# A change to a kernel

A Trainium2 kernel in Tile. Each change is traced through the code before it is run; then its result is given, and at the end why.

## The inputs

The reference program's inputs, by name, type and shape:

~~~text
x: float32 [3125, 128]
src: int32 [103125]
dst: int32 [103125]
edge_attr_4: float32 [103125, 4]
edge_weight: float32 [103125]
L0_gnn_W1: float32 [128, 128]
L0_gnn_as1: float32 [4, 32]
L0_gnn_ad1: float32 [4, 32]
L0_gnn_b1: float32 [128]
L0_gnn_W2: float32 [128, 128]
L0_gnn_as2: float32 [4, 32]
L0_gnn_ad2: float32 [4, 32]
L0_gnn_b2: float32 [128]
L0_gnn_W3: float32 [128, 512]
L0_gnn_as3: float32 [4, 128]
L0_gnn_ad3: float32 [4, 128]
L0_gnn_b3: float32 [128]
L1_gnn_w1: float32 [128, 512]
L1_gnn_b1: float32 [512]
L1_gnn_w2: float32 [512, 128]
L1_gnn_b2: float32 [128]
L1_gnn_gamma: float32 [128]
L1_gnn_beta: float32 [128]
L2_gnn_Wk: float32 [6, 128, 128]
L2_gnn_bk: float32 [6, 128]
L2_gnn_bias: float32 [128]
L3_gnn_W_edge: float32 [4, 128, 128]
L3_gnn_b_edge: float32 [4, 128]
L3_gnn_W_ih: float32 [384, 128]
L3_gnn_W_hh: float32 [384, 128]
L3_gnn_b_ih: float32 [384]
L3_gnn_b_hh: float32 [384]
~~~

## The kernel

This version passes the check below. Parts that the changes do not touch are left out, as marked.

~~~python
import math
from collections import defaultdict, deque
from contextlib import ExitStack
import concourse.bass as bass
import concourse.tile as tile
from concourse import mybir
from concourse._compat import with_exitstack
F32 = mybir.dt.float32
BF16 = mybir.dt.bfloat16
F16 = mybir.dt.float16
F32R = mybir.dt.float32r
FP8 = mybir.dt.float8e4
# ... lines 13 to 16 left out
OP = mybir.AluOpType
AX = mybir.AxisListType
PSUM = bass.MemoryType.PSUM
DRAM = bass.MemoryType.DRAM
N = 3125
E = 103125
P = 128
NT = 25
NP = NT * P
# ... lines 26 to 31 left out
CW = 448
QB = 16
QG = 8
NC7 = 7
NE = N + N % 2
CS = [min(CW, NE - c * CW) for c in range(NC7)]
# ... lines 38 to 43 left out
class Plan:
    def __init__(self):
        self.todo, self.now = defaultdict(list), -10 ** 6
    def at(self, step, fn):
        self.todo[max(step, self.now + 0.01)].append(fn)
    def stages(self, gen, step, gap=1):
        def go(t):
            if next(gen, self) is not self:
                self.at(t + gap, lambda: go(t + gap))
        self.at(step, lambda: go(step))
    def run(self, step):
        self.now = step
# ... lines 56 to 59 left out
        self.now = step
# ... lines 61 to 64 left out
class Gnn:
# ... lines 66 to 68 left out
    def consts(self):
        nc, tc = self.nc, self.tc
        self.dp = self.ctx.enter_context(tc.tile_pool(name="dram", bufs=1, space=DRAM))
        cp = self.cp = self.ctx.enter_context(tc.tile_pool(name="consts", bufs=1))
# ... lines 73 to 99 left out
        self.xT = cp.tile([P, NP], F32, name="xT")
# ... lines 101 to 112 left out
        V = nc.vector
# ... lines 114 to 148 left out
        V.tensor_scalar(lo, si, 127, None, op0=OP.bitwise_and)
        nc.scalar.activation(rb[:, :, 0], lo, AF.Copy, bias=1.0)
        hi = ep.tile([P, W], I32, name="hi")
        V.tensor_scalar(hi, si, 7, None, op0=OP.logical_shift_right)
# ... lines 153 to 165 left out
        V.tensor_tensor(sel, m01, m23, op=OP.is_ge)
        V.tensor_scalar(s1, s1, 15.0, 1.0, op0=OP.mult, op1=OP.add)
        V.tensor_scalar(s3, s3, 3840.0, 256.0, op0=OP.mult, op1=OP.add)
        V.tensor_tensor(s1, s1, sel, op=OP.mult)
        V.scalar_tensor_tensor(s3, sel, 0.5, s3, op0=OP.is_lt, op1=OP.mult)
# ... lines 171 to 178 left out
    def build_pools(self, ctx):
        tc = self.tc
        self.bp = ctx.enter_context(tc.tile_pool(name="build", bufs=2))
        self.bps = ctx.enter_context(tc.tile_pool(name="buildp", bufs=2, space=PSUM))
    def first(self, t):
        nc, V = self.nc, self.nc.vector
# ... lines 185 to 199 left out
        nc, V = self.nc, self.nc.vector
# ... lines 201 to 221 left out
        V = self.nc.vector
# ... lines 223 to 237 left out
    def dense(self, t, qa):
# ... lines 239 to 249 left out
        pv = ps[:, :, 0:50 * QG].rearrange("p d (k a g) -> p d k a g", k=2, a=NT)
# ... lines 251 to 269 left out
    def build(self, plan, first, rate):
# ... lines 271 to 275 left out
        for t in range(NT):
# ... lines 277 to 285 left out
            else:
                s = rate * (t - first)
                plan.stages(self.first(t), int(s) - 16, 4)
                plan.stages(self.keys(t), int(s) - 6, 3)
                for k, qa in enumerate(self.groups(t)):
                    sk = int(s + k * rate * QG / SL)
                    if qa % QB == 0:
                        plan.at(sk - 1, lambda t=t, qa=qa: self.onehots(t, qa))
                    plan.at(sk, lambda t=t, qa=qa: self.dense(t, qa))
    def load_x(self, lp, pp):
# ... lines 296 to 298 left out
        nb = N // P
        nc.scalar.dma_start(xn[:, 0:nb], x[0:nb * P].rearrange("(t p) f -> p t f", p=P))
        r = N - nb * P
        nc.scalar.dma_start(xn[0:r, nb], x[nb * P:N])
        nc.scalar.dma_start(xn[r:P, nb], x[0:P - r])
        for t0 in range(0, NT, 4):
            k = min(4, NT - t0)
            ps = pp.tile([P, 4, P], F32, name="pt", bufs=2)
            for t in range(k):
                nc.tensor.transpose(ps[:, t], xn[:, t0 + t], self.identf)
            nc.scalar.activation(self.xT[:, t0 * P:(t0 + k) * P], ps[:, :k].rearrange("p t f -> p (t f)"),
                                 AF.Copy)
    def segs(self, c):
        lo, hi = c * CW, c * CW + CS[c]
        o = []
        while lo < hi:
            t, p0 = divmod(lo, P)
            n = min(P - p0, hi - lo)
            o.append((lo - c * CW, t, p0, n))
# ... lines 318 to 323 left out
    def gat_consts(self):
# ... lines 325 to 328 left out
        nc.vector.memset(self.bad, 0.0)
        self.mean1 = self.cp.tile([P, P], F32, name="mean1")
# ... lines 331 to 336 stand in the diff
            nc.scalar.dma_start(self.cols[nm], self.i[nm].rearrange("(p o) -> p o", o=1))
    def logit_weights(self, lp, wp):
        nc, V = self.nc, self.nc.vector
        self.W, self.wuv, self.uv = {}, {}, {}
        for L in (1, 2, 3):
            C = P if L == 3 else 32
            D = 4 * C
            w = self.W[L] = wp.tile([P, D], F32, name=f"W{L}")
            nc.sync.dma_start(w, self.i[f"L0_gnn_W{L}"])
            self.wuv[L] = wp.tile([P, 8], F32, name=f"wuv{L}")
            self.uv[L] = wp.tile([P, NT, 8], F32, name=f"uv{L}")
            for k, nm in enumerate(("as", "ad")):
                tmp = lp.tile([P, 512], F32, name="tmp", bufs=6)[:, 0:D]
                self.bcast(None, self.i[f"L0_gnn_{nm}{L}"], D, nm, tmp)
                V.tensor_tensor(tmp, w, tmp, op=OP.mult)
                V.tensor_reduce(self.wuv[L][:, 4 * k:4 * k + 4], tmp.rearrange("p (h c) -> p h c", h=4),
                                axis=AX.X, op=OP.add)
        self.level(self.W[3].rearrange("p (h c) -> p h c", h=4), 4, wp.tile([P, 4], F32, name="m3"))
    def level(self, w, n, m):
        V = self.nc.vector
        V.tensor_reduce(m, w, axis=AX.X, op=OP.add)
        V.tensor_scalar(m, m, 1.0 / P, None, op0=OP.mult)
        V.tensor_tensor(w, w, m[:, :, None].to_broadcast([P, n, P]), op=OP.subtract)
    def logit_tiles(self, L, hT, t0, t1):
        nc = self.nc
        for a in range(t0, t1, 8):
            k = min(8, t1 - a)
            pu = self.bank()[:, 0:8 * k]
            for t in range(k):
                nc.tensor.matmul(pu[:, 8 * t:8 * t + 8], hT[:, (a + t) * P:(a + t + 1) * P], self.wuv[L],
                                 start=True, stop=True)
            nc.scalar.activation(self.uv[L][:, a:a + k].rearrange("p t k -> p (t k)"), pu, AF.Copy)
    def halves(self, pool, src, name, bufs=1):
        V = self.nc.vector
# ... lines 371 to 376 left out
        V.tensor_tensor(lo, src, hi.bitcast(F32), op=OP.subtract)
        return hr, lo
    def logits(self, L, gp, pool_js):
        nc, V = self.nc, self.nc.vector
        uv = self.uv[L]
# ... lines 382 to 385 left out
        pt = self.bank()[:8, :P]
        nc.tensor.matmul(pt, mm, self.identf, start=True, stop=True)
        m1 = gp.tile([8, 1], F32, name="m1")
        V.tensor_reduce(m1, pt, axis=AX.X, op=OP.max)
        dg = gp.tile([8, 8], F32, name="dg8")
        V.tensor_scalar(dg, self.identf[:8, :8], m1, None, op0=OP.mult)
        pb = self.bank()[:, 0:8]
# ... lines 393 to 397 left out
        V.tensor_reduce(self.bad[:, L:L + 1], ru, axis=AX.X, op=OP.max)
# ... lines 399 to 401 left out
        b = lambda k: um[:, None, k:k + 4].to_broadcast([P, NT, 4])
        e = gp.tile([P, NT, 4], F32, name="e")
        V.tensor_tensor(e, uv[:, :, 4:8], b(8), op=OP.max)
        V.tensor_tensor(e, e, b(4), op=OP.min)
        V.tensor_tensor(e, e, b(0), op=OP.add)
# ... lines 407 to 411 left out
        V.tensor_tensor(d, d, b(8), op=OP.add)
        cj = gp.tile([P, NT, 4], F32, name="cj")
        nc.scalar.activation(cj, d, AF.Exp, scale=-0.8)
        pj = gp.tile([P, NT, 4], F32, name="pj")
        nc.scalar.activation(pj, d, AF.Exp)
        for j in pool_js:
            nc.scalar.activation(pj[:, j], d[:, j], AF.Exp, scale=0.2)
        return pj, cj, d, et
    def wins(self, c):
        n = CS[c]
# ... lines 422 to 424 left out
    def cast(self, pd, c, r, rows, h=0):
        m_ = rows.stop - rows.start
        for k, (o, l0, m) in enumerate(self.wins(c)):
            for q in range(len(r)):
# ... lines 429 to 435 stand in the diff
        pj, cj, dj, et = self.logits(L, gp, pool_js)
        td = []
        for k in range(2):
            pt = self.bank()
# ... lines 440 to 443 left out
            td.append(self.dp.tile([4, NP], F32, name=f"td{L}{k}"))
# ... lines 445 to 448 left out
        order = [(c, h) for c in range(NC7) for h in range(4)]
        es, tps, tss = {}, {}, {}
        def products(js):
            per = 512 // D
            for a in range(0, len(js), per):
                jj = js[a:a + per]
                k = len(jj)
                ps = self.bank()
                for q, j in enumerate(jj):
                    nc.tensor.matmul(ps[:, q * D:(q + 1) * D], h_[:, j * P:(j + 1) * P], self.W[L],
                                     start=True, stop=True)
                V.tensor_tensor(xp[:, jj[0]:jj[0] + k], ps[:, :k * D].rearrange("p (j h c) -> p j h c", j=k, h=4),
                                pj[:, jj[0]:jj[0] + k, :, None].to_broadcast([P, k, 4, C]), op=OP.mult)
# ... lines 462 to 468 stand in the diff
            tps[c, h] = nb.get("p", pp).tile([P, 512], F32, name="tp", bufs=2)
            nc.scalar.activation(tps[c, h][:, :CS[c]], tss[c, h][0][:, :CS[c]], AF.Copy)
        def exps(x, g):
            while g >= NG:
                x, g = x + 1, g - NG
            if x < len(order):
                c, h = order[x]
                n = CS[c]
                for j in groups[g]:
                    if j in pool_js:
# ... lines 479 to 484 stand in the diff
            products(groups[g])
        before()
        for k in range(-24, 0):
            plan.run(k)
        for g in range(nb["a"]):
            exps(0, g)
        start()
        for x, (c, h) in enumerate(order):
            n, lo = CS[c], c * CW
            tp = tps.pop((c, h))
            py = pp.tile([P, 512], F32, name="py", bufs=nb["y"])
            S = pp.tile([P, 512], F32, name="pS", bufs=nb["s"]) if L < 3 else None
            if x + 1 < len(order):
                plan.at(x * NG, lambda x=x: load(*order[x + 1]))
                plan.at(x * NG + 3, lambda x=x: rows(*order[x + 1]))
            for g, js in enumerate(groups):
                items = plan.items(x * NG + g)
# ... lines 502 to 508 stand in the diff
                        w[q] = gp.tile([P, CW], F32, name="wd", bufs=nb["w"])[:, :n]
                        V.scalar_tensor_tensor(w[q], tp[:, :n], cj[:, j, h:h + 1],
                                               self.A8[c][:, j, :n], op0=OP.max, op1=OP.mult)
                if x == 0 and g + ahead < NG:
                    products(groups[g + ahead])
# ... lines 514 to 516 left out
                for q, j in enumerate(js):
                    if L == 3:
# ... lines 519 to 522 left out
                if len(js) > 1:
                    for fn in items[half:]:
                        fn()
                for q, j in enumerate(js):
                    if L < 3:
                        qs = (q + 1) % 4
                        nc.tensor.matmul(S[32 * qs:32 * qs + 32, :n], pj[:, j, h:h + 1].to_broadcast([P, 32]),
                                         w[q], start=(g == 0), stop=(j + 4 >= NT))
                if len(js) == 1:
                    for fn in items[half:]:
                        fn()
            if nb["d"] < 0:
                heads(c, h, py, S)
            else:
                plan.at((x + 1) * NG + nb["d"], lambda c=c, h=h, py=py, S=S: heads(c, h, py, S))
            if h == 3:
                chunk(c, (x + 1) * NG + nb["d"])
        return len(order) * NG
    def recips(self, c, sd, gp):
        nc, V = self.nc, self.nc.vector
        n, nq = CS[c], sd.shape[0]
        m = 16
        k = 4 * n // m
        sq = gp.tile([P, nq, 16], F32, name="sq4", bufs=2)
        nc.sync.dma_start(sq[:k, :, :m], sd[:, 0:4 * n].rearrange("q (k m) -> k q m", m=m))
        yield
        yield
        su = sq[:k, 0, :m]
        if nq > 1:
            su = gp.tile([P, 16], F32, name="su4")[:k, :m]
            V.tensor_reduce(su, sq[:k, :, :m].rearrange("p q m -> p m q"), axis=AX.X, op=OP.add)
        V.reciprocal(su, su)
        rd = self.dp.tile([1, 4 * CW], F32, name=f"rd{nq}", bufs=2)
# ... lines 556 to 562 stand in the diff
            n = CS[c]
            if h == 0:
                parts["y"] = gp.tile([P, 4, CW], F32, name="y4")
# ... lines 566 to 569 left out
            if c < NC7 - 1:
                nc.sync.dma_start(parts["d"][:, h * n:h * n + n], s1[0:P:32, :n])
            else:
                if h == 0:
                    parts["s"] = self.bank()
                nc.tensor.matmul(parts["s"][32 * h:32 * h + 32, :n], self.o8.to_broadcast([P, 32]), s1[:, :n],
                                 start=True, stop=True)
        def tail(c):
            n, lo = CS[c], c * CW
            y4 = parts["y"]
            last = c == NC7 - 1
            r = gp.tile([P, CW], F32, name="rb")
            o = gp.tile([P, CW], F32, name="ysb")
            if last:
                V.reciprocal(r[:, :n], parts["s"][:, :n])
            else:
                gen = self.recips(c, parts["d"], gp)
            pc = self.bank()
            for h in range(4):
                nc.tensor.matmul(pc[32 * h:32 * h + 32, :n], self.quads, y4[:, h, :n], start=True, stop=True)
            yield
            if last:
                V.tensor_tensor(o[:, :n], pc[:, :n], r[:, :n], op=OP.mult)
            else:
                nc.scalar.activation(o[:, :n], pc[:, :n], AF.Copy)
                rd = yield from gen
                for h in range(4):
                    nc.sync.dma_start(r[32 * h:32 * h + 32, :n], rd[0:1, h * n:h * n + n].to_broadcast([32, n]))
                yield
                V.tensor_tensor(o[:, :n], o[:, :n], r[:, :n], op=OP.mult)
            yield
            nc.scalar.activation(h_[:, lo:lo + n], o[:, :n], AF.Relu, bias=self.cols[f"L0_gnn_b{L}"])
            if last:
# ... lines 603 to 611 stand in the diff
        V.tensor_scalar(less, self.identf, -1.0 / P, None, op0=OP.add)
        V.tensor_scalar(fill, self.identf, 0.25, None, op0=OP.mult)
        V.tensor_scalar(fill[:, P - 1:P], fill[:, P - 1:P], -0.25, None, op0=OP.add)
        def heads(c, h, py, S):
            n = CS[c]
            if h == 0:
                ys[c] = self.dp.tile([1, 4 * CW], F32, name="sd1", bufs=2), []
            ys[c][1].append(sp.tile([P, CW], F32, name="ysb", bufs=6))
            nc.scalar.activation(ys[c][1][h][:, :n], py[:, :n], AF.Copy)
            if c < NC7 - 1:
                nc.sync.dma_start(ys[c][0][:, h * n:h * n + n], ys[c][1][h][P - 1:P, :n])
            else:
                plan.stages(scaled(c, h, ys[c][1]), plan.now + 1)
        def scaled(c, h, y):
            n, nw = CS[c], len(self.wins(c))
            pv = self.bank()
            for k, (o, l0, m) in enumerate(self.wins(c)):
                nc.tensor.matmul(pv[:, k:k + 1], y[h][:, o:o + P], self.identf[:, P - 1:P], start=True, stop=True)
            v = sp.tile([P, nw, 1], F32, name="nr", bufs=2)
            V.reciprocal(v[:, :, 0], pv[:, 0:nw])
            vh = self.halves(sp, v, "vr", 2)
            yield
            pR = self.bank()
            self.cast(pR, c, vh, slice(0, P))
            yh = y[h][:, :n]
            V.tensor_tensor(yh, yh, pR[:, :n], op=OP.mult)
            if h:
                V.tensor_tensor(y[0][:, :n], y[0][:, :n], yh, op=OP.add)
        def tail(c):
            n, lo = CS[c], c * CW
            sd, y = ys.pop(c)
            x = sp.tile([P, CW], F32, name="xc")[:, :n]
            nc.sync.dma_start(x, x_[:, lo:lo + n])
            last = c == NC7 - 1
            rd = None if last else (yield from self.recips(c, sd, sp))
            r = []
            def row(h):
                r.append(sp.tile([P, CW], F32, name="rb", bufs=2)[:, :n])
                nc.sync.dma_start(r[h], rd[0:1, h * n:h * n + n].to_broadcast([P, n]))
            V.tensor_scalar(x, x, self.cols["L0_gnn_b3"], None, op0=OP.add)
            z = y[0][:, :n]
            if last:
                yield
                yield
            else:
                row(0)
                row(1)
                yield
                for h in range(4):
                    V.tensor_tensor(y[h][:, :n], y[h][:, :n], r[h], op=OP.mult)
                    if h < 2:
                        row(h + 2)
                    if h:
                        V.tensor_tensor(z, z, y[h][:, :n], op=OP.add)
                        yield
            pz = self.bank()
            nc.tensor.matmul(pz[:, :n], less, x, start=True, stop=False)
            nc.tensor.matmul(pz[:, :n], fill, z, start=False, stop=True)
            yield
            nc.scalar.activation(x, pz[:, :n], AF.Copy)
            pR = yield from self.rstd(c, x, sp)
# ... lines 673 to 683 stand in the diff
        for k, (o, l0, m) in enumerate(self.wins(c)):
            nc.tensor.matmul(pv[:, k:k + 1], sq[:, o:o + P], self.mean1[:, 0:1], start=True, stop=True)
        v = gp.tile([P, 3, nw, 1], F32, name="nv", bufs=4)
        V.tensor_scalar(v[:, 0, :, 0], pv[:, 0:nw], 1e-5, None, op0=OP.add)
        nc.gpsimd.tensor_tensor(v[:, 1, :, 0], v[:, 0, :, 0], self.mhalf.to_broadcast([P, nw]), op=OP.pow)
        yield
        V.tensor_tensor(v[:, 2], v[:, 1], v[:, 1], op=OP.mult)
        V.scalar_tensor_tensor(v[:, 2], v[:, 2], -0.5, v[:, 0], op0=OP.mult, op1=OP.mult)
        V.scalar_tensor_tensor(v[:, 2], v[:, 2], 1.5, v[:, 1], op0=OP.add, op1=OP.mult)
        vh = self.halves(gp, v[:, 2], "vh", 4)
        yield
# ... lines 695 to 709 stand in the diff
        self.nc.sync.dma_start(t, ap.rearrange("(k p) -> p k", p=P))
        return t
    def index(self, gp):
        nc, V = self.nc, self.nc.vector
# ... lines 714 to 735 left out
        for x in (ix, ty):
            ps = self.bank()
# ... lines 738 to 744 left out
    def degrees(self, gp, pp):
        nc, V = self.nc, self.nc.vector
        B, W, M = 13, EC + 1, 65
        si = lambda c, m: self.i["src"]
        mw = gp.tile([P, 13], F32, name="mw")
        pd = pp.tile([P, 512], F32, name="deg")
        sec = lambda ap, c, m: ap[0:P * EC].rearrange("(p c) -> p c", c=EC)[:, c:c + m]
        for k, c0 in enumerate(range(0, W, M)):
# ... lines 753 to 756 left out
            for t, nm in ((si, "src"), (w, "edge_weight")):
                ap = self.i[nm]
# ... lines 759 to 764 left out
            two = lambda ap: ap[:, 0:m, None].to_broadcast([P, m, 2])
# ... lines 766 to 799 left out
        V.tensor_reduce(mx, deg, axis=AX.X, op=OP.max)
# ... lines 801 to 814 left out
        V.tensor_tensor(deg, deg, self.sw, op=OP.subtract)
        V.tensor_scalar(deg, deg, iv, None, op0=OP.mult)
# ... lines 817 to 824 left out
        nc, V = self.nc, self.nc.vector
# ... lines 826 to 836 left out
    def late(self, left, mid, adj, small, pp, tps, tpp, plan, k0):
        nc, tc, V, i = self.nc, self.tc, self.nc.vector, self.i
        act = nc.scalar.activation
        TS = 512.0
        xT = self.xT
        now = [k0]
        self.bank = lambda: pp.tile([P, 512], F32, name="bk", bufs=3)
        acc = lambda: pp.tile([P, 512], F32, name="py", bufs=2)
# ... lines 845 to 867 left out
        flat = hl[0].rearrange("p j t k o -> p (j t k o)")
        cols = lambda a, m: flat.bitcast(F32)[:, a * P:(a + m) * P].rearrange("p (k o) -> p k o", o=P)
        wl, wk, wt, wm, wq = cols(0, 10), cols(10, 6), cols(16, 10), cols(26, 10), cols(36, 4)
# ... lines 871 to 927 left out
        def lanes(t0):
            m = min(4, NT - t0)
            ps = tpp.tile([P, 4, P], F32, name="tp", bufs=2)
            for t in range(m):
                nc.tensor.transpose(ps[:, t], xT[:, (t0 + t) * P:(t0 + t + 1) * P], self.identf)
# ... lines 933 to 935 left out
        def sums(c, pu, js):
            for j in js:
                for k in range(2):
                    nc.tensor.matmul(pu[:, :CS[c]], lx[:, k, j], self.A8[c][:, j, :CS[c]],
# ... lines 940 to 944 left out
        tabs = [self.dp.tile([NP * 4, 2 * P], F16, name=f"tab{k}") for k in range(2)]
        tp = [tpp, 2]
        def keep(c, h, gp):
            n, lo = CS[c], c * CW
# ... lines 949 to 952 left out
            if c == NC7 - 1:
                for b in (hhi, hlo):
                    act(b[:, NE:NP], b.bitcast(F32)[:, 0:NP - NE], AF.Copy)
        def trans(c, s, gp):
# ... lines 957 to 960 left out
            for t in [t for t in range(NT) if c in ct(t) and ct(t) <= kept[s]]:
                ps = tp[0].tile([P, 512], F32, name="tp", bufs=tp[1])
                ts = slice(t * P, t * P + P)
                for q, (a, b) in enumerate(((hhi, wh), (hhi, wo), (hlo, wh))):
                    nc.tensor.matmul(ps, a[:, ts], b[:, 0:4].rearrange("p t o -> p (t o)"),
# ... lines 966 to 971 left out
                def todo(t=t, ts=ts, tb=tb):
                    V.tensor_tensor(d[:, t, :, 1], tb, d[:, t, :, 0], op=OP.subtract)
                    nc.sync.dma_start(tabs[s % 2].rearrange("(n t) o -> n (t o)", t=4)[ts],
# ... lines 975 to 977 left out
            if todo:
                todo()
# ... lines 980 to 985 stand in the diff
            u = gp.tile([P, CW], F32, name="u")
            V.scalar_tensor_tensor(u[:, :n], pu[:, :n], 1.0 / 1024, x, op0=OP.mult, op1=OP.subtract)
            yield
            pz = tpp.tile([P, 512], F32, name="deg")
            hid = []
            for k in range(5):
                if k < 4:
                    ps = self.bank()
                    nc.tensor.matmul(ps[:, :n], w1[:, k], u[:, :n], start=True, stop=True)
                    hid.append(gp.tile([P, CW], F32, name="hid", bufs=2)[:, :n])
                    act(hid[k], ps[:, :n], AF.Relu, bias=b1[:, k:k + 1])
# ... lines 997 to 999 left out
            z = gp.tile([P, CW], F32, name="z", bufs=2)[:, :n]
            V.scalar_tensor_tensor(z, pz[:, :n], b2, x, op0=OP.add, op1=OP.add)
# ... lines 1002 to 1012 stand in the diff
            nc.tensor.matmul(pa[:, :n], wab[:, 0], x, start=True, stop=True)
# ... lines 1014 to 1021 stand in the diff
        pu = acc()
        full = (NC7 - 1) * CW // P
# ... lines 1024 to 1029 left out
        while plan.todo:
            step()
        small.close()
        gm = mid.enter_context(tc.tile_pool(name="mid", bufs=1))
# ... lines 1034 to 1036 left out
        plan.stages(dense(0, pu, gm), now[0])
        for c in range(1, NC7):
# ... lines 1039 to 1041 left out
            plan.stages(dense(c, pu, gm), now[0])
        adj.close()
        right = small.enter_context(tc.tile_pool(name="gated", bufs=1, side="right"))
        JG = 5
        runs = []
        for s in range(4):
            cs = [c for c in range(NC7) if c * CW < G0[s]]
            if G0[s] % CW:
                cs.insert(2, cs.pop())
            js = range(0, NT, JG)
            cj = [(c, j) for c in cs[:2] for j in js[:-1]] + [(c, js[-1]) for c in cs[:2]]
            cj += [(c, j) for c in cs[2:] for j in js]
            runs += [(s, c, min(-(-CS[c] // SL), (G0[s] - c * CW) // SL), j) for c, j in cj]
        ats, aks = {}, {}
        def load(q):
            if q < len(runs):
                s, c, nh, j0 = runs[q]
                ats[q] = right.tile([P, 7, JG, SL], U16, name="at1", bufs=3)
                nc.sync.dma_start(ats[q][:, :nh], self.AT[c, :, :nh, j0:j0 + JG, :])
        def split(q):
            if q < len(runs):
                nh = runs[q][2]
                at = ats.pop(q)
                lo = right.tile([P, 7, JG, SL], U16, name="at0", bufs=2)
                V.tensor_scalar(lo[:, :nh], at[:, :nh], 0x0f0f, None, op0=OP.bitwise_and)
                V.tensor_scalar(at[:, :nh], at[:, :nh], 4, 0x0f0f, op0=OP.logical_shift_right, op1=OP.bitwise_and)
                aks[q] = [a.bitcast(FP8).rearrange("p h j (q b) -> p h j q b", b=2) for a in (lo, at)]
# ... lines 1069 to 1075 left out
        def gated(s, c, pa, gp):
            n, lo = CS[c], c * CW
# ... lines 1078 to 1084 left out
            a_, h_ = (ah, al), (hhi[:, lo:lo + n], hlo[:, lo:lo + n])
            if s == 3:
                spare.append(spare.pop(0))
                room = spare[-1]
            g = []
            for k in range(2):
                ps = self.bank()
                product(ps, 7 + k, h_, n, True, False)
                product(ps, 4 + k, a_, n, False, True)
                g.append(gp.tile([P, CW], F32, name=f"s{k}")[:, :n] if s < 3 else room[:, k, :n])
                act(g[k], ps[:, :n], AF.Sigmoid, bias=brz[:, k:k + 1])
                yield
            r, z = g
            pn, pi = self.bank(), self.bank()
            product(pn, 9, h_, n, True, True)
            product(pi, 6, a_, n, True, True)
            V.scalar_tensor_tensor(r, pn[:, :n], bh[:, 2:3], r, op0=OP.add, op1=OP.mult)
# ... lines 1102 to 1108 stand in the diff
            V.tensor_tensor(r, h_[0].bitcast(F32), nn, op=OP.subtract)
            V.tensor_tensor(r, r, h_[1].bitcast(F32), op=OP.add)
            yield
            V.tensor_tensor(r, r, z, op=OP.mult)
            V.tensor_tensor(r, r, nn, op=OP.add)
            keep(c, r, gp)
            yield
            yield
# ... lines 1117 to 1126 stand in the diff
            V.tensor_tensor(nn, nn, xT[:, lo:lo + n], op=OP.add)
            yield
# ... lines 1129 to 1135 stand in the diff
                ob = gp.tile([P, P], F32, name="o", bufs=2)
                act(ob, ps[:, :P], AF.Copy)
                m = min(m, N - (lo + o + l0))
                nc.sync.dma_start(self.out[lo + o + l0:lo + o + l0 + m], ob[l0:l0 + m])
                yield
        idx, dk = self.idx, self.dk
        self.hit = right.tile([P, KG], F32, name="hit")
        iod = right.tile([P, SW], BF16, name="iod")
        nc.gpsimd.iota(iod, pattern=[[1, SW]], base=0, channel_multiplier=0, allow_small_or_imprecise_dtypes=True)
        zz = right.tile([P, P], F16, name="zz")
# ... lines 1146 to 1154 left out
        for s in range(4):
            for c in range(NC7):
                lo, hi = c * CW, c * CW + CS[c]
                left[s, c] = {("e", k) for q, k in queue if q == s and max(spans[k][0], G0[s], lo) <
                              min(spans[k][1], hi)}
                if lo < G0[s]:
                    left[s, c].add("d")
        got, pgs, at = [], {}, [0, 0.0]
        B = 12
        def place(s, c):
            if (s, c) not in pgs:
                if left[s, c] == {"d"}:
                    pgs[s, c] = acc()
                else:
                    pgs[s, c] = tp[0].tile([P, 512], F32, name="pg", bufs=2)
                    nc.tensor.matmul(pgs[s, c][:, :CS[c]], zz, hl[s % 2][:, 0].rearrange("p t k o -> p (t k o)")[:, 0:CS[c]],
                                     start=True, stop=False, skip_group_check=True)
            return pgs[s, c]
        def ready(s, c, x):
            left[s, c].discard(x)
            if not left[s, c]:
                gates.append(gated(s, c, pgs.pop((s, c)), right))
        def feed(rate):
            at[1] += rate
            while at[1] >= 1:
# ... lines 1180 to 1182 left out
                    at[1] = min(at[1], 1.0)
                if got and (len(got) == B or not more):
                    take(*got.pop(0))
                if more:
                    s, k = queue[at[0]]
                    g = right.tile([P, 2, P], F16, name="g", bufs=B)
                    nc.gpsimd.indirect_dma_start(
                        out=g.rearrange("p k o -> p (k o)"), out_offset=None,
                        in_=tabs[s % 2],
                        in_offset=bass.IndirectOffsetOnAxis(ap=idx[:, k:k + 1], axis=0))
                    lo, hi, l0 = spans[k]
                    oh = right.tile([P, SW], U8, name="oh", bufs=B)
                    V.tensor_scalar(oh[:, :hi - lo], iod[:, lo - l0:hi - l0], dk[:, k:k + 1], 0.0, op0=OP.is_equal,
                                    op1=OP.add, accum_out=self.hit[:, k:k + 1])
                    got.append((s, k, g, oh))
                    at[0] += 1
        def take(s, k, g, oh):
            lo, hi, l0 = spans[k]
            lo = max(lo, G0[s])
            for c in range(lo // CW, (hi - 1) // CW + 1):
                a, b = max(lo, c * CW), min(hi, c * CW + CS[c])
                pg = place(s, c)
                for q in range(2):
                    nc.tensor.matmul(pg[:, a - c * CW:b - c * CW], g[:, q], oh.bitcast(FP8)[:, a - spans[k][0]:b - spans[k][0]],
# ... lines 1207 to 1213 left out
        for q, (s, c, nh, j0) in enumerate(runs):
# ... lines 1215 to 1217 left out
            for j in range(j0, j0 + JG, m):
# ... lines 1219 to 1226 left out
                if len(hl) < 2 and len(ended) == NC7:
                    mid.close()
                    hl.append(mid.enter_context(tc.tile_pool(name="hl1p", bufs=1)).tile(
                        [P, NT, 4, 2, P], F16, name="hl1"))
                    tps.close()
                    tp[:] = [tps.enter_context(tc.tile_pool(name="gatedp", bufs=1, space=PSUM)), 1]
# ... lines 1233 to 1235 left out
        while plan.todo or gates or moves or got or at[0] < len(queue):
            feed(RT * max(step(), 1.5))
        if "xT" in self.dbg:
            nc.sync.dma_start(self.dbg["xT"][:, 0:N], xT[:, 0:N])
    def verdict(self, gp):
        nc, V = self.nc, self.nc.vector
# ... lines 1242 to 1265 left out
    def general(self):
        nc, tc, V, i = self.nc, self.tc, self.nc.vector, self.i
        G = nc.gpsimd
        B = EP
        IO = bass.IndirectOffsetOnAxis
        with ExitStack() as cx:
            cp = cx.enter_context(tc.tile_pool(name="gc", bufs=1))
            wp = cx.enter_context(tc.tile_pool(name="gw", bufs=1))
            pp = cx.enter_context(tc.tile_pool(name="gps", bufs=1, space=PSUM))
            dp = cx.enter_context(tc.tile_pool(name="gd", bufs=1, space=DRAM))
# ... lines 1276 to 1281 left out
            spare = cp.tile([B, 1], F32, name="spare")
# ... lines 1283 to 1297 left out
            def pt(name):
                return pp.tile([P, 512], F32, name="gp_" + name)
# ... lines 1300 to 1353 left out
            def norm(z, name):
                k = tl([B, 5], "n_k")
                d = tl([B, P], name)
                q = tl([B, P], "n_q")
                V.tensor_reduce(k[:, 0:1], z, axis=AX.X, op=OP.add)
                V.tensor_scalar(k[:, 0:1], k[:, 0:1], 1.0 / P, None, op0=OP.mult)
                V.tensor_scalar(d, z, k[:, 0:1], None, op0=OP.subtract)
                V.tensor_tensor(q, d, d, op=OP.mult)
                V.tensor_reduce(k[:, 1:2], q, axis=AX.X, op=OP.add)
                V.tensor_scalar(k[:, 1:2], k[:, 1:2], 1.0 / P, 1e-5, op0=OP.mult, op1=OP.add)
                G.tensor_tensor(k[:, 2:3], k[:, 1:2], self.mhalf[:B], op=OP.pow)
                V.tensor_tensor(k[:, 3:4], k[:, 2:3], k[:, 2:3], op=OP.mult)
                V.scalar_tensor_tensor(k[:, 3:4], k[:, 3:4], -0.5, k[:, 1:2], op0=OP.mult, op1=OP.mult)
                V.scalar_tensor_tensor(k[:, 4:5], k[:, 3:4], 1.5, k[:, 2:3], op0=OP.add, op1=OP.mult)
                V.tensor_scalar(d, d, k[:, 4:5], None, op0=OP.mult)
                return d
# ... lines 1370 to 1374 left out
            def gat(L, src_t, dst_t, res=None):
# ... lines 1376 to 1536 left out
            with nodes() as iv:
                x = rows(hd[0], iv, "h")
                xT = flip(x, "hT")
# ... lines 1540 to 1613 left out
            with nodes() as iv:
                z = tl([B, P], "o")
                V.tensor_tensor(z, rows(hd[1], iv, "h"), rows(cur_t, iv, "xp2"), op=OP.add)
                put(self.out, iv, norm(z, "nd"))
@with_exitstack
def tile_gnn(ctx, tc, ins, out, dbg=None, stop=99):
# ... lines 1620 to 1622 left out
    g.consts()
    g.gat_consts()
    def banks(pool, name, bufs):
        g.bank = lambda: pool.tile([P, 512], F32, name=name, bufs=bufs)
    pools = lambda cx, nm, side=None: (cx.enter_context(tc.tile_pool(name=nm, bufs=1, side=side)),
                                       cx.enter_context(tc.tile_pool(name=nm + "p", bufs=1, space=PSUM)))
    ca, cw = ExitStack(), ExitStack()
    wp = cw.enter_context(tc.tile_pool(name="gatw", bufs=1))
    with ExitStack() as c1:
        ep, pp = pools(c1, "edge", "right")
        g.edges(ep, pp)
        g.load_x(ep, pp)
        g.logit_weights(ep, wp)
        g.x_d = g.dp.tile([P, NP], F32, name="x_d")
        nc.sync.dma_start(g.x_d, g.xT)
    adj = ca.enter_context(tc.tile_pool(name="adj", bufs=1, side="right"))
    g.A8 = [adj.tile([P, NT, CW], FP8, name=f"A8{c}") for c in range(NC7)]
    with ExitStack() as c2:
        g.build_pools(c2)
        gp, pp = pools(c2, "gat1")
        g.bank = lambda: g.bps.tile([P, 2, 512], F32, name="bd", bufs=2)[:, 0]
# ... lines 1644 to 1651 stand in the diff
    if stop >= 2:
        with ExitStack() as c2:
            gp, pp = pools(c2, "gat2")
            banks(pp, "bk", 2)
# ... lines 1656 to 1663 stand in the diff
        small, big, late, mid, cm, tps = (ExitStack() for _ in range(6))
        pp = late.enter_context(tc.tile_pool(name="lps", bufs=1, space=PSUM))
        tpp = tps.enter_context(tc.tile_pool(name="lpt", bufs=1, space=PSUM))
        sp = small.enter_context(tc.tile_pool(name="g3s", bufs=1, side="right"))
        gp = big.enter_context(tc.tile_pool(name="g3b", bufs=1))
        scr = big.enter_context(tc.tile_pool(name="g3c", bufs=1, side="right"))
        banks(pp, "bk", 3)
# ... lines 1671 to 1677 stand in the diff
        if stop >= 6:
            g.late(late, mid, ca, small, pp, tps, tpp, plan, k)
            flag = g.verdict(g.cp)
        else:
            plan.finish()
            if "xT" in dbg:
                nc.sync.dma_start(dbg["xT"], g.xT)
        cm.close()
        small.close()
        mid.close()
        ca.close()
        tps.close()
        late.close()
    else:
        ca.close()
        cw.close()
    if stop >= 7:
        fast = nc.values_load(flag, min_val=0, max_val=1)
        with tc.If(fast < 1):
            g.general()
_INS = ['x', 'src', 'dst', 'edge_attr_4', 'edge_weight', 'L0_gnn_W1', 'L0_gnn_as1', 'L0_gnn_ad1', 'L0_gnn_b1',
# ... lines 1699 to 1701 left out
def kernel(**inputs):
# ... lines 1703 to 1705 left out
    from concourse import mybir as _mybir
    from concourse.bass_utils import run_bass_kernel_spmd as _run
# ... lines 1708 to 1718 left out
~~~

## The check

Each version is built for the chip and then run in the instruction-level simulator with its race detector on. The run must end, and the outputs must be finite and agree with the reference within bounds. A version can fail by a data race, a semaphore race, a deadlock, NaN or inf, wrong values, a read of memory that it has not written, or a refusal by the build. The simulator fills memory that was never written with NaN and refuses most reads of bytes that still belong to an earlier tile. Tile gives a tile its slot at its first write; tiles of one tag take their slots in the order in which the code first writes them, while other ready work may be reordered; a deadlock over slots is found when the kernel is built.

## Change 1, to the kernel above

~~~diff
--- before.py
+++ after.py
@@ -331,6 +331,8 @@
         nc.vector.memset(self.mean1, 1.0 / P)
         self.mhalf = self.cp.tile([P, 1], F32, name="mhalf")
         nc.vector.memset(self.mhalf, -0.5)
+        self.eps = self.cp.tile([P, 1], F32, name="eps")
+        nc.vector.memset(self.eps, 1e-5)
         self.cols = {}
         for k, nm in enumerate(("L0_gnn_b1", "L0_gnn_b2", "L0_gnn_b3")):
             self.cols[nm] = self.cp.tile([P, 1], F32, name=nm)
@@ -429,7 +431,8 @@
                 idn = self.identr if len(r) == 2 else self.identf
                 self.nc.tensor.matmul(pd[rows, o + l0:o + l0 + m], r[q][:, k, h:h + 1].to_broadcast([P, m_]),
                                       idn[:, l0:P], start=(q == 0), stop=(q == len(r) - 1))
-    def gat(self, L, h_, gp, pp, plan, pool_js, heads, chunk, nb, start, ahead=2, before=lambda: None):
+    def gat(self, L, h_, gp, pp, plan, js, heads, chunk, nb, start, ahead=2, before=lambda: None):
+        pool_js, max_js = js
         nc, V = self.nc, self.nc.vector
         C = P if L == 3 else 32
         D = 4 * C
@@ -462,7 +465,7 @@
                 if L == 3:
                     nc.scalar.activation(xp[:, jj[0], :, C - 1], pj[:, jj[0]], AF.Copy)
         def load(c, h):
-            tss[c, h] = [gp.tile([P, CW], F32, name=f"ts{k}", bufs=1 + k) for k in range(2 if pool_js else 1)]
+            tss[c, h] = [gp.tile([P, CW], F32, name=f"ts{k}", bufs=2 if max_js else 1 + k) for k in range(2 if pool_js else 1)]
             for k, t in enumerate(tss[c, h]):
                 nc.sync.dma_start(t[:, :CS[c]], td[k][h:h + 1, c * CW:c * CW + CS[c]].to_broadcast([P, CS[c]]))
         def rows(c, h):
@@ -479,6 +482,9 @@
                         es[x, j] = e = gp.tile([P, CW], F32, name="wc", bufs=nb["e"])
                         nc.scalar.activation(e[:, :n], tss[c, h][1][:, :n], AF.Relu, bias=dj[:, j, h:h + 1])
                         nc.scalar.activation(e[:, :n], e[:, :n], AF.Exp, scale=0.8)
+                    elif j in max_js:
+                        es[x, j] = e = gp.tile([P, CW], F32, name="wm", bufs=nb["m"])
+                        V.tensor_scalar(e[:, :n], tss[c, h][0][:, :n], cj[:, j, h:h + 1], None, op0=OP.max)
         load(*order[0])
         rows(0, 0)
         for g in range(ahead):
@@ -502,7 +508,7 @@
                 exps(x, g + nb["a"])
                 w = {}
                 for q, j in enumerate(js):
-                    if j in pool_js:
+                    if (x, j) in es:
                         w[q] = es.pop((x, j))[:, :n]
                         nc.gpsimd.tensor_tensor(w[q], w[q], self.A8[c][:, j, :n], op=OP.mult)
                     else:
@@ -556,7 +562,7 @@
         nc.sync.dma_start(rd[0, 0:4 * n].rearrange("(k m) -> k m", m=m), su)
         yield
         return rd
-    def gat_small(self, L, h_, gp, pp, plan, pool_js, nb, start, *a):
+    def gat_small(self, L, h_, gp, pp, plan, js, nb, start, *a):
         nc, V = self.nc, self.nc.vector
         parts = {}
         def heads(c, h, py, pS):
@@ -603,9 +609,9 @@
                 V.tensor_copy(h_[:, NE:NP], h_[:, 0:NP - NE])
             yield
             self.logit_tiles(L + 1, h_, lo // P, NT if last else (lo + CW) // P)
-        self.gat(L, h_, gp, pp, plan, pool_js, heads, lambda c, x: plan.stages(tail(c), x + 1), nb, start, *a)
+        self.gat(L, h_, gp, pp, plan, js, heads, lambda c, x: plan.stages(tail(c), x + 1), nb, start, *a)
         plan.finish()
-    def gat_large(self, h_, x_, gp, sp, pp, plan, pool_js, nb, start):
+    def gat_large(self, h_, x_, gp, sp, pp, plan, js, nb, start):
         nc, V = self.nc, self.nc.vector
         ys = {}
         less, fill = (sp.tile([P, P], F32, name=nm) for nm in ("less", "fill"))
@@ -673,11 +679,11 @@
             V.tensor_tensor(h_[:, lo:lo + n], x, pR[:, :n], op=OP.mult)
             if c == NC7 - 1:
                 V.tensor_copy(h_[:, NE:NP], h_[:, 0:NP - NE])
-        return self.gat(3, h_, gp, pp, plan, pool_js, heads, lambda c, x: plan.stages(tail(c), x + 1), nb, start)
-    def rstd(self, c, z, gp, nq=1):
+        return self.gat(3, h_, gp, pp, plan, js, heads, lambda c, x: plan.stages(tail(c), x + 1), nb, start)
+    def rstd(self, c, z, gp):
         nc, V = self.nc, self.nc.vector
         nw = len(self.wins(c))
-        sq = gp.tile([P, CW], F32, name="sq", bufs=nq)
+        sq = gp.tile([P, CW], F32, name="sq")
         nc.scalar.activation(sq[:, :CS[c]], z, AF.Square)
         yield
         pv = self.bank()
@@ -695,15 +701,31 @@
         pR = self.bank()
         self.cast(pR, c, vh, slice(0, P))
         return pR
-    def norm(self, c, z, out, gp, nq):
+    def rstd_wide(self, c, z, room):
+        nc, V = self.nc, self.nc.vector
+        n = CS[c]
+        y, v = room[:, 0, :n], room[:, 1, :n]
+        nc.scalar.activation(y, z, AF.Square)
+        yield
+        pv = self.bank()
+        nc.tensor.matmul(pv[:, :n], self.mean1, y, start=True, stop=True)
+        nc.scalar.activation(v, pv[:, :n], AF.Identity, bias=self.eps)
+        nc.gpsimd.tensor_tensor(y, v, self.mhalf.to_broadcast([P, n]), op=OP.pow)
+        yield
+        yield
+        V.tensor_tensor(v, v, y, op=OP.mult)
+        V.scalar_tensor_tensor(v, v, -0.5, y, op0=OP.mult, op1=OP.mult)
+        V.scalar_tensor_tensor(y, v, 1.5, y, op0=OP.add, op1=OP.mult)
+        return y
+    def norm(self, c, z, out, room):
         nc, V = self.nc, self.nc.vector
         n = CS[c]
         pm = self.bank()
         nc.tensor.matmul(pm[:, :n], self.mean1, z, start=True, stop=True)
         V.tensor_tensor(z, z, pm[:, :n], op=OP.subtract)
         yield
-        pR = yield from self.rstd(c, z, gp, nq)
-        V.tensor_tensor(out, z, pR[:, :n], op=OP.mult)
+        pR = yield from self.rstd_wide(c, z, room)
+        V.tensor_tensor(out, z, pR, op=OP.mult)
         yield
     def col(self, pool, ap, name, k=1):
         t = pool.tile([P, k], F32, name=name)
@@ -980,6 +1002,11 @@
             if s == 0:
                 ended.append(c)
         ended = []
+        rooms = [self.A8[0].rearrange("p j n -> p (j n)")[:, 0:CW * 24].bitcast(F32).rearrange(
+            "p (a k n) -> p a k n", a=3, k=2)[:, a] for a in range(3)]
+        def room():
+            rooms.append(rooms.pop(0))
+            return rooms[-1]
         def dense(c, pu, gp):
             n, lo = CS[c], c * CW
             x = xT[:, lo:lo + n]
@@ -1002,11 +1029,11 @@
             act(x, x, AF.Identity, bias=bt)
             sr = gp.tile([P, CW], F32, name="sr")
             nc.sync.dma_start(sr[:, :n], self.deg_d[0:1, lo:lo + n].to_broadcast([P, n]))
-            pR = yield from self.rstd(c, z, gp, 2)
-            V.tensor_tensor(z, z, pR[:, :n], op=OP.mult)
+            pR = yield from self.rstd_wide(c, z, room())
+            V.tensor_tensor(z, z, pR, op=OP.mult)
             V.scalar_tensor_tensor(z, z, ga, x, op0=OP.mult, op1=OP.add)
             yield
-            yield from self.norm(c, z, x, gp, 2)
+            yield from self.norm(c, z, x, room())
             pb, pa = self.bank(), self.bank()
             nc.tensor.matmul(pb[:, :n], wab[:, 1], x, start=True, stop=True)
             V.tensor_tensor(z, pb[:, :n], sr[:, :n], op=OP.mult)
@@ -1014,8 +1041,8 @@
             V.tensor_tensor(z, z, pa[:, :n], op=OP.add)
             V.scalar_tensor_tensor(z, z, bs, x, op0=OP.add, op1=OP.add)
             yield
-            pR = yield from self.rstd(c, z, gp, 2)
-            V.tensor_tensor(x, z, pR[:, :n], op=OP.mult)
+            pR = yield from self.rstd_wide(c, z, room())
+            V.tensor_tensor(x, z, pR, op=OP.mult)
             keep(c, x, gp)
             moves.append(trans(c, 0, gp))
         plan.stages(weights(), now[0] + 5)
@@ -1102,7 +1129,7 @@
             V.tensor_tensor(r, r, pi[:, :n], op=OP.add)
             yield
             if s == 3:
-                plan.stages(final(c, r, z, h_, room[:, 2, :n], gp), now[0])
+                plan.stages(final(c, r, z, h_, room, gp), now[0])
                 return
             nn = gp.tile([P, CW], F32, name="nn")[:, :n]
             act(nn, r, AF.Tanh, bias=bi[:, 2:3])
@@ -1117,10 +1144,11 @@
             while len(hl) < 2:
                 yield
             moves.append(trans(c, s + 1, gp))
-        spare = flat.bitcast(F32)[:, 0:12 * CW].rearrange("p (a k n) -> p a k n", a=4, k=3)
+        spare = flat.bitcast(F32)[:, 0:20 * CW].rearrange("p (a k n) -> p a k n", a=4, k=5)
         spare = [spare[:, a] for a in range(4)]
-        def final(c, r, z, h_, nn, gp):
+        def final(c, r, z, h_, room, gp):
             n, lo = CS[c], c * CW
+            nn = room[:, 2, :n]
             act(nn, r, AF.Tanh, bias=bi[:, 2:3])
             V.tensor_tensor(r, h_[0].bitcast(F32), nn, op=OP.subtract)
             V.tensor_tensor(r, r, h_[1].bitcast(F32), op=OP.add)
@@ -1129,7 +1157,7 @@
             V.tensor_tensor(r, r, z, op=OP.mult)
             V.tensor_tensor(r, r, nn, op=OP.add)
             yield
-            yield from self.norm(c, r, z, gp, 2)
+            yield from self.norm(c, r, z, room[:, 3:5])
             for o, l0, m in self.wins(c):
                 ps = self.bank()
                 nc.tensor.transpose(ps[:, :P], z[:, o:o + P], self.identf)
@@ -1644,8 +1672,8 @@
         plan = Plan()
         g.logit_tiles(1, g.xT, 0, NT)
         with ExitStack() as cm:
-            g.gat_small(1, g.xT, gp, pp, plan, [1, 4, 7, 10, 13, 16, 19, 22],
-                        dict(y=1, s=1, w=12, e=5, a=2, d=-1), lambda: cm.enter_context(tc.manual_schedule()), 7,
+            g.gat_small(1, g.xT, gp, pp, plan, ([1, 4, 7, 10, 13, 16, 19, 22], [2, 8, 14, 20]),
+                        dict(y=1, s=1, w=9, e=5, m=3, a=2, d=-1), lambda: cm.enter_context(tc.manual_schedule()), 7,
                         lambda: g.build(plan, 4, 7.25))
     if "hA" in dbg:
         nc.sync.dma_start(dbg["hA"], g.xT)
@@ -1656,8 +1684,8 @@
             plan = Plan()
             plan.stages(g.index(gp), 20, 2)
             with ExitStack() as cm:
-                g.gat_small(2, g.xT, gp, pp, plan, [1, 4, 7, 10, 13, 16, 19, 22],
-                            dict(y=2, s=2, w=12, e=6, a=2, d=1), lambda: cm.enter_context(tc.manual_schedule()))
+                g.gat_small(2, g.xT, gp, pp, plan, ([1, 4, 7, 10, 13, 16, 19, 22], [2, 14]),
+                            dict(y=2, s=2, w=10, e=6, m=2, a=2, d=1), lambda: cm.enter_context(tc.manual_schedule()))
     if "hB" in dbg:
         nc.sync.dma_start(dbg["hB"], g.xT)
     if stop >= 3:
@@ -1671,7 +1699,7 @@
         plan = Plan()
         plan.stages(g.degrees(scr, tpp), 2, 1.0)
         plan.stages(g.amax(scr), 4, 1)
-        k = g.gat_large(g.xT, g.x_d, gp, sp, pp, plan, [5, 11, 17, 23], dict(y=2, s=1, w=7, e=4, a=2, d=1, p=tpp),
+        k = g.gat_large(g.xT, g.x_d, gp, sp, pp, plan, ([5, 11, 17, 23], []), dict(y=2, s=1, w=7, e=4, m=1, a=2, d=1, p=tpp),
                         lambda: cm.enter_context(tc.manual_schedule()))
         big.close()
         cw.close()
~~~

### Trace

1. The hunks, in order.
 - `gat_consts`: new `eps` tile [P, 1] in `cp`, set to 1e-5.
 - `gat`: the argument `js` unpacks to `pool_js, max_js`.
 - `load`: tag `ts0` gets two slots when `max_js` is non-empty.
 - `exps`: new tag `wm` with `nb["m"]` slots, written by VectorE.
 - Consumer loop: the test becomes `(x, j) in es`.
 - `gat_small`, `gat_large`: argument renamed and passed through.
 - `rstd`: loses `nq`, so `sq` has one slot.
 - `rstd_wide` is new and `norm` takes `room`.
 - `rooms`: three [P, 2, 448] F32 views over `self.A8[0]`, used by `dense`.
 - `spare` grows from three to five rows per room, and `final` uses rows 3 and 4.
 - Three call sites get new lists and slot counts.

2. `eps`. `nc.vector.memset(self.eps, 1e-5)` sits in `gat_consts`, called right after `consts`, in the pool that outlives everything. It is written before `act(v, pv, Identity, bias=self.eps)`. The operand is a [P, 1] SBUF pointer, which ScalarE takes as a bias. Closed.

3. `wm` slots. Is three enough for layer 1? `stop=(j + 4 >= NT)` and the four quadrants imply groups of four, so NG is 7. The list [2, 8, 14, 20] falls in groups 0, 2, 3 and 5. With `a=2`, the tile of group g+2 is written before group g is consumed, so the live window is three groups.
 - Window 0 to 2 holds tiles 2 and 8.
 - Window 2 to 4 holds 8 and 14.
 - Window 3 to 5 holds 14 and 20.
 - Window 5, 6, next 0 holds 20 and the next 2.
 The most is two live against three slots. Layer 2 has [2, 14], groups 0 and 3, so at most one live against two slots. Layer 3 has an empty list, so the tag is never used.

4. `es` membership and values. Layer 1's two lists share no j, so each key is written once and popped once. The old path computes max(tp, cj) times A8 in one instruction; the new one computes max(ts0, cj) on VectorE and multiplies by A8 on GpSimd. `tp` is a ScalarE copy of `tss[c, h][0]`, so the values agree. All GpSimd operands are in SBUF.

5. `ts0` with two slots. `load(*order[x + 1])` is planned at x*NG, while `exps(x, ...)` in layer 1 still reads `tss[c, h][0]` through group 5. Two slots hold heads x and x+1; the load for x+2 comes one head later, after the readers of x. Closed. With `max_js` empty, layer 3 keeps `1 + k`.

6. `rstd_wide` arithmetic. The mean of squares is broadcast by `mean1` [P, P], eps is added, and y = v^-0.5 on GpSimd. Then v becomes v*y, then -0.5*v*y, and y becomes (v+1.5)*y. That is the Newton step of `rstd`. `pv` is one bank of at most 448 floats, read by ScalarE only; GpSimd sees only SBUF. Correct.

7. `spare` size. 20*448 = 8960 floats, or 35840 bytes. `hl1` has the shape [P, 25, 4, 2, 128] F16, 51200 bytes, and `flat` indexes `hl[0]` in that same form. Rows 3 and 4 are distinct from g (0 and 1) and nn (2). `norm` receives [P, 2, n]. Closed on bounds.

8. `rooms` size. `A8[0]` is 25*448 = 11200 fp8 bytes; CW*24 = 10752 bytes gives 2688 floats, and 3*2*448 = 2688. The start is the tile's start, so alignment follows it. Closed.

9. Does a room overwrite `A8[0]` before chunk 0's sums? `dense(0, pu, gm)` consumes the `pu` that the sums of chunk 0 fill, and its room writes come after `u` reads `pu`. Later chunks use `self.A8[c]` with c at least 1. So the content of `A8[0]` is dead by then.

10. Three rooms, rotated. Each `dense` takes three. A room is live from `Square` to the product that uses y, a few yields later, and tracked accesses order reuse. A mixed-up room would need three `room()` calls by other chunks within those few yields; `dense` separates its own calls by further stages. No fault shown.

11. Lifetime of `A8[0]`. `adj = ca.enter_context(tc.tile_pool(name="adj", ..., side="right"))` holds A8, and `g.late(late, mid, ca, small, ...)` passes `ca` as `adj`. Inside `late` the loop over c ends with `plan.stages(dense(c, pu, gm), now[0])`, and the next line is `adj.close()`. Does `dense(6)` run before the close? `stages` only calls `self.at(step, ...)`, which appends to `todo` at no earlier than `now + 0.01`. The generator starts in a later `step()`. Nothing between the final `plan.stages` and `adj.close()` steps the plan.

12. So all of `dense(6)` is written after the pool closed, its three `room()` calls included. In the old code this was harmless: after the sums, `dense` touched `gm`, `xT` and PSUM only, and `mid.close()` waits for `len(ended) == NC7`. The new code has no such wait for `adj`.

13. Who gets the bytes? `right = small.enter_context(tc.tile_pool(name="gated", ..., side="right"))` opens at once on the same side, after `small.close()` and `adj.close()`. Its tiles `at1` (three slots), `at0`, `iod`, `zz`, `hit`, `g` and `oh` go where A8 stood. `iod`'s iota and the memory of `zz` are set up before the main loop; `load` and `split` are called around the runs.

14. What follows? Tile makes the release of a tile depend on all its accessors, so the release of `A8[0]` must wait for the products of `dense(6)` that read y in a room. A `gated` tile on those bytes waits for that release at its first write. On GpSimd the iota into `iod` is written ahead of `dense(6)`'s `pow`. On the sync queue the `at1` loads can stand ahead of `nc.sync.dma_start(sr[:, :n], ...)`, which z needs before the third room can be finished.

15. The kernel is under `manual_schedule` here (`cm` is closed only after `late`), so the written order is the likely queue order. The iota waits for the release, the release waits for `dense(6)`, and `dense(6)`'s `pow` stands behind the iota: a cycle. A reordering would have to lift every `dense(6)` access to a room above the first `gated` writes. Were the release instead taken at the close, rooms and `gated` tiles would share live bytes, a clobbered read.

16. Weighing. The first gat, layer and `final` changes close. The certain fault is that `dense(6)` uses `A8[0]` after `adj.close()`. The exact placement of `gated` over `A8[0]`, and how a late access meets the release, are not printed. With releases that depend on every accessor, the forecast is a slot deadlock found at build; a read of another tile's bytes is the next likeliest form.

Verdict before the run: it deadlocks (chance of passing: 8 in 100).

### Result

The version deadlocked.

~~~text
DeadlockException: Deadlock detected!
  line 1743, in kernel: with _tile.TileContext(nc) as tc:
~~~

## Trying a fix

Steps 11, 12, 14 and 15 found this fault: the message, "DeadlockException: Deadlock detected!" with only line 1743, names no tile, but fits the wait of `gated` tiles on `dense(6)`, whose `rooms` views of `self.A8[0]` are first used after `adj.close()`. One repair is to write those uses before the close.

~~~diff
--- before.py
+++ after.py
@@ -1068,4 +1068,6 @@
                 step(lambda: sums(c, pu, range(j0, min(j0 + 3, NT))))
             plan.stages(dense(c, pu, gm), now[0])
+        while plan.todo:
+            step()
         adj.close()
         right = small.enter_context(tc.tile_pool(name="gated", bufs=1, side="right"))
~~~

Every pending stage of every `dense`, chunk 5's too if one is left, is now written while `adj` is open, so each access to a room stands ahead of the iota and the `at1` loads that take its bytes. The same loop already stands before `small.close()`. It adds no tile and no bytes. Risks: `step` is left out and likely also advances `moves`, a `dense` stage could wait for later work, or a second fault could be hidden behind this one. Chance of passing: 80 in 100.

The patched version passed the check.

The run confirms that writing every queued stage before `adj.close()` removes the deadlock; it does not name the tiles that waited, and the patched version was not run on a chip. The patch cures the fault and keeps `rooms` and `room()`. The last use of a room, `V.tensor_tensor(x, z, pR, op=OP.mult)`, stands in the last stage of `dense`, so with the rooms in `A8[0]`, and `A8[0]` in the pool that `adj.close()` closes, the patch writes all of chunk 6's stages before the close. This gives up their interleaving with the gated runs. What else `step` writes there is in left-out lines. Rooms in a pool that closes later would be another place to mend. That `step` also advances `moves` was a guess at left-out lines.

## Why change 1 failed

The rule is Tile's: a tile's release waits for every accessor of it, so an access written after a pool's close still holds back the tiles that take its bytes. That a deadlock over slots is found at build is stated with the check.

Before the change, this scratch was in `gm` tiles such as `sq` and `nv`, and `mid` closes only when `len(ended) == NC7`. Nothing in the printed lines of `dense` touched `A8[0]` after the close.

On a chip. The build stops while the instructions are being ordered, so no program exists and nothing reaches a chip.

The trace in hindsight. The forecast was right, and steps 11 to 15 decided it: the close stands before chunk 6's room accesses.

Step 12 is false in "`dense` touched `gm`, `xT` and PSUM only": it also loads `sr` from `self.deg_d`, reads weights such as `w1` and `wab`, and calls `keep`, whose printed lines write `hhi` and `hlo`. The conclusion stands, since none of the printed lines there touches `A8[0]`.

The groups of four in step 3 rest partly on left-out lines, and the gated placement over `A8[0]` in step 13 rests on the allocator, whose choice is not printed. The result settles step 15's alternative: the late access shows up as a deadlock, not as a clobbered read. It does not name the pair of step 15. Steps 9 and 10 on room reuse are not tested by the failing run, because the build stopped first; the patched version keeps `rooms` and `room()` as they are and passed. No second fault showed.

To carry over. When scratch is moved into an older tile, find where that tile's pool closes and check that every queued generator using the scratch is written before that close, or that no use written after it has to wait behind any tile of a later pool that takes bytes of the closed pool. `plan.stages` only queues work, so its call site does not show when the accesses are written.
